# A change to a kernel

A Trainium2 kernel in Tile. Each change is traced through the code before it is run; then its result is given, and at the end why.

## The inputs

The reference program's inputs, by name, type and shape:

~~~text
x: float32 [128, 64, 128]
adj: float32 [128, 64, 64]
L0_gnn_widths: float32 [20]
L0_gnn_offsets: float32 [20]
L0_gnn_w_in2f: float32 [128, 128]
L0_gnn_fw1: float32 [20, 128]
L0_gnn_fb1: float32 [128]
L0_gnn_fw2: float32 [128, 128]
L0_gnn_fb2: float32 [128]
L0_gnn_ow1: float32 [128, 128]
L0_gnn_ob1: float32 [128]
L0_gnn_ow2: float32 [128, 128]
L0_gnn_ob2: float32 [128]
L1_gnn_W1: float32 [128, 64]
L1_gnn_b1: float32 [128]
L1_gnn_W2: float32 [128, 128]
L1_gnn_b2: float32 [128]
L1_gnn_Wa: float32 [128, 128]
L1_gnn_Wd1: float32 [128, 128]
L1_gnn_bd1: float32 [128]
L1_gnn_Wd2: float32 [128, 128]
L1_gnn_bd2: float32 [128]
L2_gnn_W0: float32 [128, 128]
L2_gnn_b0: float32 [128]
L2_gnn_W1: float32 [128, 128]
L2_gnn_b1: float32 [128]
L2_gnn_W2: float32 [128, 128]
L2_gnn_b2: float32 [128]
L3_gnn_W: float32 [128, 128]
L3_gnn_b: float32 [128]
~~~

## The kernel

This version passes the check below. Parts that the changes do not touch are left out, as marked.

~~~python
from collections import deque
from itertools import chain
from contextlib import ExitStack, nullcontext
import numpy as np
import concourse.bass as bass
import concourse.tile as tile
from concourse import mybir
from concourse.masks import make_identity
from concourse._compat import with_exitstack
F32 = mybir.dt.float32
AF = mybir.ActivationFunctionType
ALU = mybir.AluOpType
AX = mybir.AxisListType
PSUM = bass.MemoryType.PSUM
DRAM = bass.MemoryType.DRAM
P = 128
A = 64
EDGES = A * A
C = 128
CUTOFF = 5.0
NG0 = 20
NG1 = 64
LN_EPS = 1e-5
GCN_EPS = 1e-6
MAGIC = 1.5 * 2.0**23
PI = float(np.pi)
TINY = float(np.finfo(np.float32).tiny)
# ... lines 28 to 31 left out
CAPS = (
# ... lines 33 to 45 left out
LOW = ((22, 22, 22, 21, 21, 22, 21, 20), (25, 25, 25, 25, 24, 24, 24, 23))
EVEN = tuple(tuple(sum(c) for c in caps) for caps in CAPS)
ODD = tuple(
    tuple(sum(c) - c[0] + low for c, low in zip(caps, lows)) for caps, lows in zip(CAPS, LOW)
)
BASES = tuple(
    tuple((sum(c[1:]),) + tuple(sum(c[1:r]) for r in range(1, 8)) for c in caps) for caps in CAPS
)
GSLOTS = tuple(tuple(4 * (a + b) for a, b in zip(*both)) for both in zip(EVEN, ODD))
CHUNKS = tuple(tuple(n // 3 for n in sizes) for sizes in GSLOTS)
MAX_SLOTS, MAX_CHUNK = max(map(max, GSLOTS)), max(map(max, CHUNKS))
ROUNDS = (5, 4, 4, 4, 4, 3, 3, 3)
FAR = -1e30
X_LIMIT = 40.0
def offsets1():
    spacing = np.float32(CUTOFF) / np.float32(NG1 - 1)
    return np.append(np.arange(NG1 - 1, dtype=np.float32) * spacing, np.float32(CUTOFF))
@with_exitstack
def dense_stack(ctx: ExitStack, tc: tile.TileContext, t: dict, out: bass.AP):
    nc = tc.nc
    x, adj = t["x"], t["adj"]
    NB = x.shape[0]
    NP = NB // 2
    GS = 4
    const = ctx.enter_context(tc.tile_pool(name="const", bufs=1))
    dram = ctx.enter_context(tc.tile_pool(name="scratch", bufs=1, space=DRAM))
    edge = ctx.enter_context(tc.tile_pool(name="edge", bufs=3))
    work = ctx.enter_context(tc.tile_pool(name="work", bufs=2))
    node = ctx.enter_context(tc.tile_pool(name="node", bufs=2))
    ps_x = ctx.enter_context(tc.tile_pool(name="ps_x", bufs=2, space=PSUM))
    ps_w = ctx.enter_context(tc.tile_pool(name="ps_w", bufs=2, space=PSUM))
    ps_n = ctx.enter_context(tc.tile_pool(name="ps_n", bufs=2, space=PSUM))
    def dram_ap(ap, offset, dims):
        return bass.AP(tensor=ap.tensor, offset=ap.offset + offset, ap=dims)
    def load_matrix(name, rows=C, queue=nc.scalar):
        w = const.tile([rows, C], F32, name=f"w_{name}")
        queue.dma_start(w, t[name])
        return w
    def load_column(name, queue=nc.scalar):
        b = const.tile([P, 1], F32, name=f"c_{name}")
        queue.dma_start(b, t[name].rearrange("(p o) -> p o", o=1))
        return b
    def load_row(name, times=1, queue=nc.scalar):
        b = const.tile([1, times * C], F32, name=f"r_{name}")
        queue.dma_start(b, dram_ap(t[name], 0, [[0, 1], [0, times], [1, C]]))
        return b
    def loads(n):
        layer, b = divmod(n, NB)
        groups = 4 if layer == 0 else 2
        span, rows = EDGES // groups, P // groups
        d = edge.tile([P, span], F32, tag="d", name=f"d_{n}")
# ... lines 97 to 101 left out
        w = edge.tile([P, EDGES], F32, tag="w", name=f"w_{n}")
        nc.sync.dma_start(w, dram_ap(weight_dram[layer], b * EDGES, [[0, P], [1, EDGES]]))
        return d, w
    ident = const.tile([P, P], F32, name="ident")
    make_identity(nc, ident)
    ones = const.tile([1, P], F32, name="ones")
    nc.vector.memset(ones, 1.0)
    neg_half = const.tile([P, NP], F32, name="neg_half")
    nc.gpsimd.memset(neg_half, -0.5)
    half_pi = const.tile([P, 1], F32, name="half_pi")
    nc.vector.memset(half_pi, PI / 2)
    x_all = const.tile([P, NP, C], F32, name="x_all")
# ... lines 114 to 116 left out
    rc_dram = dram.tile([NB, EDGES], F32, name="rc_dram")
    a2_dram = dram.tile([NB, EDGES], F32, name="a2_dram")
# ... lines 119 to 121 left out
    for q in range(4):
        cut = slice(q * 1024, (q + 1) * 1024)
        dd = work.tile([NB, 1024], F32, tag="a", name=f"rc_d{q}", bufs=3)
        nc.sync.dma_start(dd, adj_rows[:, cut])
        r = work.tile([NB, 1024], F32, tag="h", name=f"rc_r{q}")
# ... lines 127 to 132 left out
        rc = work.tile([NB, 1024], F32, tag="p", name=f"rc_{q}")
# ... lines 134 to 140 left out
    def act(*args, **kw):
        nonlocal n_act
        n_act += 1
        with tc.issue_after(table.ins) if n_act <= 400 else nullcontext():
            return nc.scalar.activation(*args, **kw)
    neg_off = [const.tile([P, 1], F32, name=f"neg_off{i}") for i in range(2)]
    coeff0 = const.tile([P, 1], F32, name="coeff0")
    width0 = const.tile([P, 1], F32, name="width0")
    fw1 = const.tile([P, 4, C], F32, name="fw1")
# ... lines 150 to 154 left out
        at = slice(32 * q, 32 * q + NG0)
# ... lines 156 to 165 left out
    w1t = const.tile([P, 2, C], F32, name="w1t")
    nc.gpsimd.memset(w1t, 0.0)
    def filter_layer(layer):
        win, w2, b1, b2, o1, c1, o2, c2 = (
            ("L0_gnn_w_in2f", "L0_gnn_fw2", "L0_gnn_fb1", "L0_gnn_fb2")
            + ("L0_gnn_ow1", "L0_gnn_ob1", "L0_gnn_ow2", "L0_gnn_ob2")
            if layer == 0
            else ("L1_gnn_WaT", "L1_gnn_W2T", "L1_gnn_b1", "L1_gnn_b2")
            + ("L1_gnn_Wd1T", "L1_gnn_bd1", "L1_gnn_Wd2T", "L1_gnn_bd2")
# ... lines 175 to 194 left out
        p["nb1"] = const.tile([P, 1], F32, name=f"nb1_{layer}")
        nc.vector.tensor_scalar(p["nb1"], p["b1"], -1.0, None, ALU.mult)
        u = ps_n.tile([P, 512], F32, tag="n", name=f"shift_{layer}")
        nc.tensor.matmul(u[:, 0:1], lhsT=p["w2"], rhs=p["b1"], start=True, stop=True)
        p["b2s"] = const.tile([P, 1], F32, name=f"b2s_{layer}")
# ... lines 200 to 205 left out
    def late_constants():
# ... lines 207 to 214 left out
        a_all = g["a"] = const.tile([P, NP, A], F32, name="a_all")
# ... lines 216 to 219 left out
        eye = const.tile([P, A], F32, name="eye")
        nc.vector.tensor_add(eye, ident[:, 0:A], ident[:, A : 2 * A])
        deg = const.tile([P, NP], F32, name="deg")
# ... lines 223 to 227 left out
        g["dinv2"] = const.tile([P, NP], F32, name="dinv2")
        g["dinv3"] = const.tile([P, NP], F32, name="dinv3")
        some = const.tile([P, NP], F32, name="some")
# ... lines 231 to 237 left out
        for i in (2, 3):
            g[f"blk{i}"] = const.tile([P, GS, P], F32, name=f"blk{i}")
            nc.gpsimd.memset(g[f"blk{i}"], 0.0)
            yield
    def layernorm(y, dst, n, name):
        stats = node.tile([P, n, 6], F32, tag=f"st{n}", name=f"st_{name}")
        mv = node.tile([P, n, 2], F32, tag=f"mv{n}", name=f"mv_{name}")
# ... lines 245 to 248 left out
        rstd = node.tile([P, n], F32, tag=f"rs{n}", name=f"rs_{name}")
# ... lines 250 to 259 left out
    def node_before(layer, p):
        w = layers[layer]
        tp = ps_n.tile([P, 512], F32, tag="n", name=f"xT_{layer}_{p}")
        nc.tensor.transpose(tp[:, 0:P], x_all[:, p, :], ident)
        xt = node.tile([P, P], F32, tag="xt", name=f"xt_{layer}_{p}")
        nc.vector.tensor_copy(xt, tp[:, 0:P])
        yield
        yp = ps_n.tile([P, 512], F32, tag="n", name=f"yT_{layer}_{p}")
        nc.tensor.matmul(yp[:, 0:P], lhsT=w["win"], rhs=xt, start=True, stop=True)
        y = node.tile([P, P], F32, tag="y", name=f"y_{layer}_{p}", bufs=3)
# ... lines 270 to 272 left out
    def node_after(layer, p, agg):
        w = layers[layer]
        u = ps_n.tile([P, 512], F32, tag="n", name=f"u_{layer}_{p}")
# ... lines 276 to 278 left out
        a = node.tile([P, P], F32, tag="na", name=f"na_{layer}_{p}")
        act(a, u[:, 0:P], AF.Abs, bias=w["c1"])
        h = node.tile([P, P], F32, tag="nh", name=f"nh_{layer}_{p}")
# ... lines 282 to 289 left out
        o = ps_n.tile([P, 512], F32, tag="n", name=f"o_{layer}_{p}")
        nc.tensor.matmul(o[:, 0:P], lhsT=ones, rhs=w["c2"], start=True, stop=False)
        nc.tensor.matmul(o[:, 0:P], lhsT=h, rhs=w["o2"], start=False, stop=True)
        y = node.tile([P, 1, C], F32, tag="ny", name=f"ny_{layer}_{p}")
# ... lines 294 to 296 left out
    def elu(ps, bias, name, twice=False):
        m = node.tile([P, 512], F32, tag="em", name=f"em_{name}")
        r = node.tile([P, 512], F32, tag="er", name=f"er_{name}")
# ... lines 300 to 310 left out
    def graph_convs(k):
        pairs = slice(k * GS, (k + 1) * GS)
        xs = x_all[:, pairs, :]
        def bank(name):
            ps = ps_n.tile([P, 512], F32, tag="n", name=f"{name}_{k}")
            return ps, ps.rearrange("p (s c) -> p s c", s=GS)
        def normal(i):
# ... lines 318 to 328 left out
            nT = node.tile([P, GS, P], F32, tag=f"nT{i}", name=f"nT{i}_{k}")
# ... lines 330 to 332 left out
        def times(name, lhs, rhs):
            flat, ps = bank(name)
            for s in range(GS):
                nc.tensor.matmul(ps[:, s, :], lhsT=lhs(s), rhs=rhs(s), start=True, stop=True)
            y = node.tile([P, GS, P], F32, tag="gy", name=f"gy_{name}_{k}")
            nc.vector.tensor_copy(y, ps)
            return y
        def biased(name, bias, lhs, rhs):
            flat, ps = bank(name)
            nc.tensor.matmul(flat, lhsT=ones, rhs=bias, start=True, stop=False)
            for s in range(GS):
                nc.tensor.matmul(ps[:, s, :], lhsT=lhs(s), rhs=rhs(s), start=False, stop=s == GS - 1)
            return ps
# ... lines 346 to 349 left out
        xt = node.tile([P, 512], F32, tag="gxt", name=f"gxt_{k}")
# ... lines 351 to 364 left out
        z = node.tile([P, GS, C], F32, tag="gz", name=f"gz2_{k}")
# ... lines 366 to 372 left out
        z = node.tile([P, GS, C], F32, tag="gz", name=f"gz3_{k}")
# ... lines 374 to 379 left out
    half = const.tile([P, 1], F32, name="half")
    nc.vector.memset(half, 0.5)
    neg_one = const.tile([P, 1], F32, name="neg_one")
    nc.vector.memset(neg_one, -1.0)
    def gaussians(n, d):
        w = layers[n // NB]
        act(d, d, AF.Square, bias=w["off"])
        act(d, d, AF.Exp, scale=w["coeff"])
    def halves(layer, k, weights, agg):
        if layer == 0:
            q, h = 2 * (k // 2), k % 2
            at = [(q + j, 512 * h) for j in range(2)]
            wv = weights.rearrange("f (q h e) -> f q h e", q=4, h=2)[:, q : q + 2, h, :]
            av = agg.rearrange("f (q h i) -> f q h i", q=4, h=2)[:, q : q + 2, h, :]
        else:
            at = [(j, 512 * k) for j in range(2)]
            wv = weights.rearrange("f (q c e) -> f q c e", q=2, c=4)[:, :, k, :]
            av = agg.rearrange("f (q c i) -> f q c i", q=2, c=4)[:, :, k, :]
        return at, wv, av
    def weigh(n, k, y, weights):
        v = weights[:, k * 1024 : (k + 1) * 1024].rearrange("f (i j) -> f i j", j=A)
        o = (n % 2) * A
        nc.gpsimd.tensor_tensor(
            v, v, y[:, o : o + A].unsqueeze(1).to_broadcast([P, 16, A]), ALU.mult
        )
    def filter_in(c):
        w = c["w"]
        ps = ps_x.tile([P, 2, 512], F32, tag="x", name=f"px_{c['id']}")
        for j, (group, col) in enumerate(c["at"]):
            nc.tensor.matmul(
                ps[:, j, :], lhsT=w["w1"][:, group, :], rhs=c["d"][:, col : col + 512],
                start=True, stop=True,
            )
        a = work.tile([P, 2, 512], F32, tag="a", name=f"a_{c['id']}", bufs=3)
        act(a, ps, AF.Abs, bias=w["b1"])
        act(a, a, AF.Exp, scale=-1.0)
        act(a, a, AF.Ln, scale=0.5, bias=half)
        c["ps"], c["a"] = ps, a
    def hidden(c):
        c["h"] = work.tile([P, 2, 512], F32, tag="h", name=f"h_{c['id']}")
        nc.vector.scalar_tensor_tensor(c["h"], c["ps"], c["w"]["nb1"], c["a"], ALU.max, ALU.add)
    def filter_out(c):
        c["pw"] = []
        for j in range(2):
            pw = ps_w.tile([P, 512], F32, tag="w", name=f"pw_{c['id']}_{j}")
            nc.tensor.matmul(pw, lhsT=c["w"]["w2"], rhs=c["h"][:, j, :], start=True, stop=True)
            c["pw"].append(pw)
    def message(c):
        m = work.tile([P, 2, 512], F32, tag="p", name=f"m_{c['id']}")
        for j in range(2):
            nc.vector.scalar_tensor_tensor(
                m[:, j, :], c["pw"][j], c["w"]["b2s"], c["wv"][:, j, :], ALU.add, ALU.mult
            )
        c["m"] = m
    def collect(c):
        nc.vector.tensor_reduce(
            c["av"], c["m"].rearrange("f q (i j) -> f q i j", j=A), AX.X, ALU.add
        )
        if c["done"] is not None:
            background.append(c["done"])
    urgent, background = deque(), deque([late_constants()])
    def run(queue, n):
        while queue and n:
            try:
                next(queue[0])
                n -= 1
            except StopIteration:
                queue.popleft()
    N = 2 * NB
# ... lines 449 to 453 left out
    def then(layer, p, agg):
        yield from node_after(layer, p, agg)
        if layer == 1 and p % GS == GS - 1:
            background.append(graph_convs(p // GS))
    def advance(c, ready, wide):
        if wide is not None:
            message(wide)
        if ready is not None:
            hidden(ready)
        if c is not None:
            filter_in(c)
        if ready is not None:
            filter_out(ready)
        if wide is not None:
            collect(wide)
    past = [None] * 3
    agg = None
    for n in range(N):
# ... lines 472 to 476 left out
        if b % 2 == 0:
            agg = node.tile([P, 2, A], F32, tag="agg", name=f"agg_{layer}_{p}")
# ... lines 479 to 498 left out
def sparse_stack(ctx: ExitStack, tc: tile.TileContext, t: dict, out: bass.AP, flag):
    nc = tc.nc
    x, adj = t["x"], t["adj"]
    NB = x.shape[0]
    NP = NB // 2
    GS = 4
    PACE = 4
    GROUPS = [[slice(GS * q, GS * (q + 1)) for q in range(NP // GS)]]
    GROUPS.append(GROUPS[0][2:] + [slice(0, 4), slice(4, 6), slice(6, 7), slice(7, 8)])
    NS = NP // 8
    const = ctx.enter_context(tc.tile_pool(name="sconst", bufs=1))
    dram = ctx.enter_context(tc.tile_pool(name="sscratch", bufs=1, space=DRAM))
    edge = ctx.enter_context(tc.tile_pool(name="sedge", bufs=2))
    ps_n = ctx.enter_context(tc.tile_pool(name="sps_n", bufs=2, space=PSUM))
    def pair_at(n):
        return n // NP, (n + 8 * (n // NP)) % NP
    def in_order(first, last, engines):
# ... lines 516 to 522 left out
        for ins in block[start:stop]:
            if ins.engine not in names:
                continue
            if ins.engine in last_of:
                tc.add_manual_dep(
# ... lines 528 to 534 left out
    ident = const.tile([P, P], F32, name="ident")
    make_identity(nc, ident)
    ones = const.tile([P, P], BF16, name="ones")
    nc.gpsimd.memset(ones, 1.0)
    neg_half = const.tile([P, NP], F32, name="neg_half")
    nc.gpsimd.memset(neg_half, -0.5)
    half_pi = const.tile([P, 1], F32, name="half_pi")
    nc.vector.memset(half_pi, PI / 2)
    half = const.tile([P, 1], F32, name="half")
    nc.vector.memset(half, 0.5)
    one = const.tile([P, 1], F32, name="one")
    nc.vector.memset(one, 1.0)
    ln_eps = const.tile([P, 1], F32, name="ln_eps")
    nc.vector.memset(ln_eps, LN_EPS)
    neg_one = const.tile([P, 1], F32, name="neg_one")
    nc.vector.memset(neg_one, -1.0)
    row_i = const.tile([P, 5], I32, name="row_i")
# ... lines 552 to 558 left out
    columns = const.tile([P, P], F32, name="columns")
    column_i = const.tile([P, P], I32, name="column_i")
    nc.gpsimd.iota(column_i, pattern=[[1, P]], base=0, channel_multiplier=0)
    nc.vector.tensor_copy(columns, column_i)
    row = const.tile([P, 5], F32, name="row")
    nc.vector.tensor_copy(row, row_i)
    near = row[:, 3:4]
    a_all = const.tile([P, NP, A + 1], F32, name="a_all")
    adj_sorted = dram.tile([NB, A, A], F32, name="adj_sorted")
    x_sorted = [dram.tile([NB, n * C], F32, name=f"x_sorted{k}") for k, n in enumerate((48, 16))]
    x_all = const.tile([P, NP, C], F32, name="x_all")
# ... lines 570 to 581 left out
    key_of = const.tile([P, 2], F32, name="key_of")
# ... lines 583 to 586 left out
    def dram_ap(ap, offset, dims):
        return bass.AP(tensor=ap.tensor, offset=ap.offset + offset, ap=dims)
    def load_matrix(name, rows=C):
        w = const.tile([rows, C], F32, name=f"w_{name}")
        nc.scalar.dma_start(w, t[name])
        return w
    def column(name):
        return t[name].rearrange("(p o) -> p o", o=1)
    def load_column(name):
        b = const.tile([P, 1], F32, name=f"c_{name}")
        nc.scalar.dma_start(b, column(name))
        return b
    def load_terms(name):
        b = const.tile([1, C], F32, name=f"r_{name}")
        nc.scalar.dma_start(b, t[name].rearrange("(o p) -> o p", o=1))
        yield
        part_ = const.tile([1, 3, C], BF16, name=f"p_{name}")
# ... lines 604 to 608 left out
        terms = const.tile([P, GS, C], BF16, name=f"t_{name}")
# ... lines 610 to 613 left out
    def load_rows(name):
        b = const.tile([P, C], F32, name=f"b_{name}")
        nc.scalar.dma_start(b, dram_ap(t[name], 0, [[0, P], [1, C]]))
        return b
    neg_off = [const.tile([P, 1], F32, name=f"neg_off{i}") for i in range(2)]
    coeff0 = const.tile([P, 1], F32, name="coeff0")
    width0 = const.tile([P, 1], F32, name="width0")
    fw1 = const.tile([P, 3, C], F32, name="fw1")
# ... lines 622 to 628 left out
        at = slice(A * b, A * b + 3 * NG0)
# ... lines 630 to 632 left out
    table = const.tile([NB, 2, A], F32, name="table")
    places = [given[:, 2, :], const.tile([NB, A], F32, name="place1")]
    rows_on = const.tile([NB, A], F32, name="rows_on")
    odd = const.tile([P, 5], F32, name="odd")
    nc.gpsimd.memset(odd, 0.0)
    found = const.tile([P, 2, NS], F32, name="found")
    def run(queue, n):
        held = None
        while queue and n:
            try:
                held = next(queue[0])
                n -= 1
            except StopIteration:
                queue.popleft()
        return held
    def wait_steps(n):
        yield from (None for _ in range(n))
    def count(v, pool, total):
        w = pool.tile([NB, A, A - 2], BF16, tag="m", name="halves")
        n, first = A, 0
        while n > 2:
            n //= 2
            to = w[:, :, first : first + n]
            nc.vector.tensor_add(to, v[:, :, 0:n], v[:, :, n : 2 * n])
            v, first = to, first + n
            yield from wait_steps(n // 8)
        nc.vector.tensor_add(total, v[:, :, 0], v[:, :, 1])
    def rank(i, number, pool):
        key = const.tile([NB, A], F32, name=f"key{i}")
        nc.vector.scalar_tensor_tensor(key, number, float(A), order, ALU.mult, ALU.add)
        before = pool.tile([NB, A, A], BF16, tag="m", name=f"before{i}")
# ... lines 664 to 671 left out
        r_i = const.tile([NB, A], I32, name=f"r_i{i}")
        nc.vector.tensor_copy(r_i, key)
        p_i = const.tile([NB, A], I32, name=f"p_i{i}")
        q_i = const.tile([NB, A], I32, name=f"q_i{i}")
        def bits(to, low, high):
            nc.vector.tensor_scalar(p_i, r_i, 3, low, ALU.bitwise_and, ALU.logical_shift_left)
            nc.vector.tensor_scalar(q_i, r_i, 4, high, ALU.bitwise_and, ALU.logical_shift_left)
            nc.vector.tensor_tensor(p_i, p_i, q_i, ALU.bitwise_or)
            nc.vector.tensor_scalar(q_i, r_i, 3, None, ALU.logical_shift_right)
            nc.vector.tensor_tensor(p_i, p_i, q_i, ALU.bitwise_or)
            nc.vector.tensor_copy(to, p_i)
# ... lines 683 to 688 left out
    def crowded(i, number):
        over = big(f"over{i}", 9 * A).rearrange("g (r i) -> g r i", r=9)
        nc.vector.tensor_tensor(
            over, number.unsqueeze(1).to_broadcast([NB, 9, A]),
            caps[:, i, :].unsqueeze(2).to_broadcast([NB, 9, A]), ALU.is_gt,
        )
        crowd = const.tile([NB, 9], F32, name=f"crowd{i}")
        nc.vector.tensor_reduce(crowd, over, AX.X, ALU.add)
        nc.vector.tensor_tensor(crowd, crowd, most, ALU.is_gt)
        nc.vector.tensor_reduce(odd[:, 3 + i : 4 + i], crowd, AX.X, ALU.add)
    tie = const.tile([NB, A], I32, name="tie")
    nc.gpsimd.iota(tie, pattern=[[-1, A]], base=A - 1, channel_multiplier=0)
    order = const.tile([NB, A], F32, name="order")
    nc.vector.tensor_copy(order, tie)
    caps = const.tile([NB, 2, 9], F32, name="caps")
    caps_row = const.tile([1, NS, 2, 9], F32, name="caps_row")
    caps_dram = dram.tile([1, NS * 18], F32, name="caps_dram")
    most = const.tile([NB, 9], F32, name="most")
# ... lines 707 to 711 left out
    with (
        tc.tile_pool(name="count", bufs=2) as pre,
        tc.tile_pool(name="count_ps", bufs=1, space=PSUM) as ps_pre,
    ):
        entries = pre.tile([NB, A, A], F32, name="entries", bufs=1)
        some = pre.tile([NB, A, A], BF16, name="some", bufs=1)
        within = pre.tile([NB, A, A], BF16, name="within", bufs=1)
# ... lines 719 to 723 left out
        for into, at in x_parts:
# ... lines 725 to 728 left out
        total = const.tile([NB, 1], F32, name="total")
        nc.vector.tensor_reduce(total, given[:, 0:2, :], AX.XY, ALU.add)
        nc.vector.tensor_scalar(total, total, key_of[:, 0:1], key_of[:, 1:2], ALU.mult, ALU.add)
        keys = pre.tile([P, P], F32, name="keys", bufs=1)
        nc.vector.tensor_scalar(keys, ident, total, None, ALU.mult)
        keys_ps = ps_pre.tile([P, P], F32, name="keys_ps")
# ... lines 735 to 740 left out
        to = const.tile([NB, 1], U32, name="graph_to")
# ... lines 742 to 752 left out
        below = pre.tile([NB, A * A], BF16, name="below", bufs=1)
# ... lines 754 to 756 left out
    work = ctx.enter_context(tc.tile_pool(name="swork", bufs=2))
    node = ctx.enter_context(tc.tile_pool(name="snode", bufs=2))
    ps_x = ctx.enter_context(tc.tile_pool(name="sps_x", bufs=1, space=PSUM))
    ps_g = ctx.enter_context(tc.tile_pool(name="sps_g", bufs=1, space=PSUM))
    ps_w = ctx.enter_context(tc.tile_pool(name="sps_w", bufs=1, space=PSUM))
    compacting = ctx.enter_context(ExitStack())
    cpt = compacting.enter_context(tc.tile_pool(name="scompact", bufs=1))
    rings, blocks = [], {}
    fence, latest, kind = None, None, None
    def act(out_, in_, func, **kw):
        nonlocal fence, latest, kind
        now = func == AF.Sin
        if kind is None or now != kind:
# ... lines 770 to 774 left out
            kind = now
        with tc.issue_after(fence.ins) if fence is not None else nullcontext():
            latest = nc.scalar.activation(out_, in_, func, **kw)
        return latest
    codes = [const.tile([P, A], F32, name=f"code{i}") for i in range(2)]
    code_dram = [dram.tile([NB, A], BF16, name=f"code_dram{i}") for i in range(2)]
    index = const.tile([P, NP], U32, name="index")
    at_row = const.tile([P, NP], U32, name="at_row")
    place_of = const.tile([P, 8], F32, name="place_of")
    def goes_first():
        nc.vector.tensor_scalar(codes[0], places[0], row[:, 2:3], None, ALU.add)
        tp = ps_n.tile([P, 512], F32, tag="n", name="goes_first")
        nc.tensor.transpose(tp[0:A, 0:P], codes[0], ident)
        by_pair = tp[0:A, 0:P].rearrange("i (p b) -> i p b", b=2)
        for b in range(2):
            nc.vector.tensor_copy(place_of[b * A : (b + 1) * A, :], by_pair[:, 0:8, b])
    def goes_to(i):
        if i == 0:
            sorted_ = ps_n.tile([P, 512], F32, tag="n", name="sorted")[:, 0 : 3 * A]
# ... lines 794 to 799 left out
        tp = ps_n.tile([P, 512], F32, tag="n", name=f"goes_t{i}")
        nc.tensor.transpose(tp[0:A, 0:P], rows_on if i else codes[0], ident)
        by_pair = tp[0:A, 0:P].rearrange("i (p b) -> i p b", b=2)
        for b in range(2):
            to = slice(b * A, (b + 1) * A)
            nc.vector.tensor_copy(a_all[to, :, A] if i else index[to, :], by_pair[:, :, b])
        code = const.tile([P, A], BF16, name=f"code_b{i}")
# ... lines 807 to 810 left out
    def find_rows():
        tp = ps_n.tile([P, 512], F32, tag="n", name="graphs")
        nc.tensor.matmul(tp[:, 0:P], lhsT=row_wide, rhs=place_on, start=True, stop=True)
        by_pair = tp[:, 0:P].rearrange("i (p b) -> i p b", b=2)
        row_f = spare[:, 5 * P : 5 * P + NP]
        for b in range(2):
            half_ = slice(b * A, (b + 1) * A)
            nc.vector.tensor_scalar(
                row_f[half_], by_pair[half_, :, b], float(A), near[half_], ALU.mult, ALU.add
            )
        nc.vector.tensor_copy(at_row, row_f)
    perm0 = dram.tile([8, P, A], F32, name="perm0")
    perm = [perm0[p] for p in range(8)]
    perm += [dram.tile([P, A + (p > 15)], F32, name=f"perm{p}") for p in range(8, NP)]
    perm_again = [dram.tile([P, A + 1], F32, name=f"perm_again{p}") for p in range(16)]
    rows1 = [dram.tile([16 * A, 2, 40], F32, name=f"rows{s}") for s in range(NS)]
    slots = {
        (layer, name): [dram.tile([16, GSLOTS[layer][s]], dt, name=f"{name}{layer}_dram{s}") for s in range(NS)]
# ... lines 829 to 832 left out
    def part(s):
        return slice(8 * s, 8 * (s + 1))
    def big(name, n=640):
        return cpt.tile([P, 640], F32, tag="big", name=name, bufs=8)[:, 0:n]
    def scatter(into, rows, at):
        nc.gpsimd.indirect_dma_start(
            out=into, out_offset=bass.IndirectOffsetOnAxis(ap=at, axis=0),
            in_=rows, in_offset=None,
        )
    def permuted(s, again=False):
# ... lines 843 to 848 left out
        for k in range(moved + lag * (moved > 0)):
# ... lines 850 to 852 left out
            if k >= lag:
                for h in range(2):
                    at = slice(64 * h + 8 * (k - lag), 64 * h + 8 * (k - lag + 1))
                    from_ = into[k - lag].rearrange("(q h r) j -> h q r j", h=2, r=8)[h]
                    nc.sync.dma_start(ad[at, :, 0:wide], from_)
            yield
        if s == 0 and not again:
            goes_first()
            flat = ps_x.tile([P, 2, 512], F32, tag="x", name="permuted0")[:, 0, :]
# ... lines 862 to 878 left out
    def goes_on(s):
        goes[s] = cpt.tile([P, 8], U32, tag="goes", name=f"goes{s}", bufs=3)
        nc.vector.tensor_scalar(goes[s], permuted_rows[s][:, :, A], row[:, 4:5], None, ALU.add)
    def pack(layer, s, d, j):
        caps, bases = CAPS[layer][s], BASES[layer][s]
        even, odds = EVEN[layer][s], ODD[layer][s]
        def packed(name, dt):
            tile_ = cpt.tile([P, max(EVEN[layer])], dt, tag=f"{name}{layer}", name=f"{name}{layer}_{s}")
            return tile_[:, 0:even]
        dc, jc = packed("dc", F32), packed("jc", BF16)
        for r in range(8):
            to = slice(bases[r], bases[r] + caps[r])
            engine = nc.vector if layer + s == 0 and r % 2 else nc.gpsimd
            if layer == 0:
                engine.tensor_scalar(dc[:, to], d[:, r, 0 : caps[r]], -CUTOFF, None, ALU.max)
# ... lines 894 to 897 left out
        def store(name, tile_):
            for h, size in enumerate((even, odds)):
                to = dram_ap(slots[layer, name][s], h * even, [[even + odds, 64], [1, size]])
                nc.sync.dma_start(to, tile_[64 * h : 64 * (h + 1), 0:size])
        store("d", dc)
        for r in range(8):
            to = slice(bases[r], bases[r] + caps[r])
            nc.gpsimd.tensor_copy(jc[:, to], j[:, r, 0 : caps[r]])
        store("j", jc)
        w = packed("w", F32)
        if layer == 0:
            def sine():
                act(w, dc, AF.Sin, bias=half_pi, scale=PI / (2 * CUTOFF))
# ... lines 911 to 924 left out
    def spread_out(work, ahead, every):
        for n, _ in enumerate(work):
            if n % every == 0:
                next(ahead, None)
            yield
        yield from ahead
    def compact(s):
        ahead = iter(())
        if 0 < s < NS - 1:
            ahead = chain(permuted(s + 1), load_x(s + 1))
        if 0 < s < NS - 2:
            load_a(s + 2)
        yield from spread_out(nearest(s), ahead, 2 * PACE)
    def nearest(s):
# ... lines 939 to 941 left out
        comb = cpt.tile([P, 640], F32, name="comb0") if s == 0 else big(f"comb{s}")
        comb = comb.rearrange("p (r a k) -> p r a k", r=8, a=2)
        top = comb[:, :, 0, :]
        at = cpt.tile([P, 8, 40], U16, tag="at", name=f"at{s}", bufs=2)
# ... lines 946 to 949 left out
        same = big(f"same{s}")
# ... lines 951 to 955 left out
        for k in range(max(ROUNDS)):
            n, more = (sum(rounds > k + i for rounds in ROUNDS) for i in range(2))
            cut = slice(8 * k, 8 * (k + 1))
            for r in range(n):
                nc.vector.max(out=top[:, r, cut], in_=av[:, r, :])
# ... lines 961 to 1002 left out
        rows = big(f"rows{s}").rearrange("p (r a k) -> p r a k", r=8, a=2)
# ... lines 1004 to 1007 left out
    def spread_again(s, comb):
        yield from permuted(s, True)
        yield from wait_steps(4)
        goes_on(s)
        yield from spread(s, comb)
    def bounded():
# ... lines 1014 to 1016 left out
        ):
            w1 = big(f"w1_{i}", C)[0:k]
            nc.sync.dma_start(w1, t[w])
            b1 = const.tile([P, 1], F32, name=f"b1_{i}")
# ... lines 1021 to 1023 left out
        for i, (w1, b1) in enumerate(loaded):
# ... lines 1025 to 1027 left out
            u = ps_n.tile([P, 512], F32, tag="n", name=f"sum_{i}")
# ... lines 1029 to 1032 left out
    def settle():
        odds = const.tile([P, 3], F32, name="odds")
        edges = const.tile([P, 1], F32, name="edges")
# ... lines 1036 to 1041 left out
        u = ps_n.tile([P, 512], F32, tag="n", name="odd_sum")
        nc.tensor.matmul(u[0:1, 0:3], lhsT=one, rhs=odds, start=True, stop=True)
        sums_ = const.tile([1, 3], F32, name="odd_sums")
# ... lines 1045 to 1048 left out
    def loads(n, engine=nc.sync):
        yield_, late = later_loads(n, engine)
        late()
        return yield_
    def later_loads(n, engine=nc.sync):
# ... lines 1054 to 1056 left out
        at = (p % 8) * 2 * size
        assert (layer, s) in stored, "slots are read before they are written"
        d = edge.tile([P, MAX_SLOTS], F32, tag="d", name=f"d_{n}", bufs=3)
        j = edge.tile([P, MAX_SLOTS], BF16, tag="j", name=f"j_{n}")
        w = edge.tile([P, MAX_SLOTS], F32, tag="w", name=f"w_{n}")
        def load(to, name, first, n):
            (engine if name == "d" else nc.sync).dma_start(to, dram_ap(slots[layer, name][s], first, [[0, to.shape[0]], [1, n]]))
        third = size // 3
        d = d[:, 0 : size if layer else third]
        for b in range(2):
            rows, first = slice(A * b, A * (b + 1)), at + b * size
            if layer == 1:
                load(d[rows], "d", first, size)
# ... lines 1070 to 1072 left out
        def late():
            for b in range(2):
                rows, first = slice(A * b, A * (b + 1)), at + b * size
                load(j[rows, 0:size], "j", first, size)
                load(w[rows, 0:size], "w", first, size)
        return (d, j, w), late
    def load_a(s):
        a_pairs = (adj_sorted if s else adj).rearrange("(p b) i j -> (b i) p j", b=2)
        nc.sync.dma_start(a_all[:, part(s), 0:A], a_pairs[:, part(s), :])
    def load_x(s):
        for k, (first, last_) in enumerate(((0, 48), (48, A))):
            from_ = x_sorted[k].rearrange("(p b) (n c) -> b n p c", b=2, c=C)
            for b in range(2):
                at = slice(b * A + first, b * A + last_)
                nc.sync.dma_start(x_all[at, part(s), :], from_[b, :, part(s), :])
                yield
# ... lines 1089 to 1095 left out
    w1t = const.tile([P, C], F32, name="w1t")
    def filter_layer(layer):
        win, w2, b1, b2, o1, c1, o2, c2 = (
            ("L0_gnn_w_in2f", "L0_gnn_fw2", "L0_gnn_fb1", "L0_gnn_fb2")
            + ("L0_gnn_ow1", "L0_gnn_ob1", "L0_gnn_ow2", "L0_gnn_ob2")
# ... lines 1101 to 1104 left out
        if layer == 1:
            for g in range(2):
                at = slice(64 * g, 64 * g + NG1)
                nc.scalar.dma_start(w1t[at, :], t["L1_gnn_W1T"])
                nc.scalar.dma_start(neg_off[1][at, :], column("neg_offsets"))
        return dict(
# ... lines 1111 to 1116 left out
            win=load_matrix(win),
            w2=load_matrix(w2),
            o1=load_matrix(o1),
            c1=load_column(c1),
            o2=load_matrix(o2),
            c2=load_rows(c2),
        )
    layers = [filter_layer(0), filter_layer(1)]
# ... lines 1125 to 1128 left out
    g["W3"] = load_matrix("L3_gnn_WT")
    run(deque([permuted(0)]), -1)
    goes_to(0)
    find_rows()
    for s in (1, 2):
        load_a(s)
    def bank(name, n=GS):
        ps = ps_n.tile([P, 512], F32, tag="n", name=name)[:, 0 : n * P]
        return ps, ps.rearrange("p (s c) -> p s c", s=n)
    def by_pair(v):
        return v.rearrange("p (s c) -> p s c", c=P)
    def lane(q):
        return q % 2 if GROUPS[1][q].stop - GROUPS[1][q].start == GS else q
    def tiled(name, n, q):
        tag = f"c{q % 2}" if n == GS else f"c_{q}"
        return rings[0].tile([P, n * P], F32, tag=tag, name=f"{name}_{q}", bufs=4)
    def once(name, n, q):
        if n < GS and rings:
            return tiled(name, n, q)
        return node.tile([P, GS * P], F32, tag=name, name=f"{name}_{q}", bufs=1)[:, 0 : n * P]
    def layernorm(y, dst, n, name):
        stats = node.tile([P, GS, 6], F32, tag="st", name=f"st_{name}")[:, 0:n]
        mv = node.tile([P, GS, 2], F32, tag="mv", name=f"mv_{name}")[:, 0:n]
# ... lines 1152 to 1156 left out
        rstd = node.tile([P, GS], F32, tag="rs", name=f"rs_{name}")[:, 0:n]
# ... lines 1158 to 1171 left out
    def node_before(layer, q):
        w = layers[layer]
        name = f"{layer}_{q}"
        xs = x_all[:, GROUPS[layer][q], :]
        n = xs.shape[1]
        flat, ps = bank(f"xT_{name}", n)
# ... lines 1178 to 1180 left out
        xt = node.tile([P, 512], F32, tag="xt", name=f"xt_{name}", bufs=1)[:, 0 : n * P]
        act(xt, flat, AF.Copy)
        nc.gpsimd.tensor_tensor(xs, xs, w["c2"].unsqueeze(1).to_broadcast([P, n, C]), ALU.add)
        yield
        flat, ps = bank(f"y_{name}", n)
# ... lines 1186 to 1190 left out
        y = node.tile([P, n, C], F32, tag=f"y{n}", name=f"ys_{name}", bufs={GS: 3, 2: 1, 1: 2}[n])
# ... lines 1192 to 1195 left out
    g0 = const.tile([P, 1], F32, name="g0")
# ... lines 1197 to 1199 left out
    u = ps_n.tile([P, 512], F32, tag="n", name="zero_x")
    nc.tensor.matmul(u[:, 0:1], lhsT=fw1[0:32, 0, :], rhs=g0[0:32], start=True, stop=True)
    h0 = const.tile([P, 1], F32, name="h0")
    act(h0, u[:, 0:1], AF.Exp, bias=w["b1"])
    act(h0, h0, AF.Ln, scale=0.5, bias=half)
    u = ps_n.tile([P, 512], F32, tag="n", name="zero_w")
    nc.tensor.matmul(u[:, 0:1], lhsT=w["w2"], rhs=h0, start=True, stop=True)
    run(deque([node_before(0, 0)]), -1)
    for into, (from_, _) in zip(x_sorted, x_parts):
        scatter(into[:, :], from_, to)
    run(deque([compact(0)]), -1)
    zero_filter = const.tile([P, 1], F32, name="zero_filter")
    nc.vector.tensor_add(zero_filter, u[:, 0:1], w["b2"])
    def late_constants():
        yield from load_terms("L3_gnn_b")
        eye = const.tile([P, A], F32, name="eye")
        nc.vector.tensor_add(eye, ident[:, 0:A], ident[:, A : 2 * A])
        deg = const.tile([P, NP], F32, name="deg")
# ... lines 1218 to 1224 left out
        g["dinv2"] = const.tile([P, NP], F32, name="dinv2")
        g["dinv3"] = const.tile([P, NP], F32, name="dinv3")
        some = const.tile([P, NP], F32, name="some")
# ... lines 1228 to 1237 left out
    zblk = const.tile([P, GS, P], F32, name="zblk")
    nc.gpsimd.memset(zblk, 0.0)
    def zero_share(q, agg):
        n = agg.shape[1]
        rows = zero_rows.pop(q)
        for b in range(2):
            at = slice(b * A, (b + 1) * A)
            nc.vector.tensor_scalar(zblk[at, :, at], rows[at], 0.0, None, ALU.is_equal)
        yield
        _, ps = bank(f"zT_{q}", n)
        for s in range(n):
            nc.tensor.transpose(ps[:, s, :], zblk[:, s, :], ident)
        yield True
        zt = by_pair(once("zt", n, q))
        act(zt, ps, AF.Copy)
        yield
        _, ps = bank(f"zs_{q}", n)
        y = feats[0, q]
        for s in range(n):
            nc.tensor.matmul(ps[:, s, :], lhsT=y[:, s, :], rhs=zt[:, s, :], start=True, stop=True)
        yield True
        nc.vector.scalar_tensor_tensor(agg, ps, zero_filter, agg, ALU.mult, ALU.add)
        yield
    def load_nodes(layer, q):
        first, n = GROUPS[layer][q].start, GROUPS[layer][q].stop - GROUPS[layer][q].start
        codes = node.tile([P, GS * P], BF16, tag="cb", name=f"cb_{layer}_{q}")[:, 0 : n * P]
        nc.sync.dma_start(codes, dram_ap(code_dram[layer], first * P, [[0, P], [1, n * P]]))
        node_codes[layer, q] = codes
        if layer == 0:
            rows = node.tile([P, GS, A], F32, tag="zr", name=f"zr_{q}")
            for s in range(GS):
                nc.sync.dma_start(rows[:, s, :], perm[first + s][:, 0:A])
            zero_rows[q] = rows
    zero_rows, node_codes = {}, {}
    def node_after(layer, q, agg):
# ... lines 1273 to 1278 left out
        elif q < len(GROUPS[1]) - 1:
            yield
# ... lines 1281 to 1310 left out
        y = by_pair(once("ny", n, q))
        xs = x_all[:, GROUPS[layer][q], :]
        nc.vector.tensor_add(y, ps, xs)
        yield
# ... lines 1315 to 1336 left out
    def scaled(i, q):
        pairs, blk = GROUPS[1][q], blocks[lane(q)]
        dinv = g[f"dinv{i}"]
        for h in range(2):
            at = slice(h * A, (h + 1) * A)
            nc.gpsimd.tensor_tensor(
                blk[at, :, at], a_all[at, pairs, 0:A],
                dinv[at, pairs].unsqueeze(2).to_broadcast([A, blk.shape[1], A]), ALU.mult,
            )
    def normal(i, q, nT):
        pairs, blk = GROUPS[1][q], blocks[lane(q)]
        n = blk.shape[1]
        _, ps = bank(f"nT{i}_{q}", n)
        for s in range(n):
            nc.tensor.transpose(ps[:, s, :], blk[:, s, :], ident)
        yield True
        dinv = g[f"dinv{i}"][:, pairs]
        nc.vector.tensor_mul(nT, ps, dinv.unsqueeze(2).to_broadcast([P, n, P]))
    def copy(to, ps, q):
        act(to, ps, AF.Copy)
    normals = {}
    def normals_of(q):
        for i in (2, 3):
            scaled(i, q)
            yield from wait_steps(4)
            at = GROUPS[1][q].start - GS
            nT = small[i][:, at : at + blocks[q].shape[1], :]
            yield from normal(i, q, nT)
            yield
            normals[i, q] = nT
    def graph_convs(q):
        pairs = GROUPS[1][q]
        xs = x_all[:, pairs, :]
        n = xs.shape[1]
        def times(name, lhs, rhs):
            _, ps = bank(f"{name}_{q}", n)
            for s in range(n):
                nc.tensor.matmul(ps[:, s, :], lhsT=lhs(s), rhs=rhs(s), start=True, stop=True)
            yield True
            y = by_pair(tiled(f"gy_{name}", n, q))
            copy(y, ps, q)
            yield
            return y
        if n == GS:
            scaled(2, q)
            yield from wait_steps(2)
# ... lines 1383 to 1424 left out
        flat, ps = bank(f"o3_{q}", n)
        nc.tensor.matmul(
            flat, lhsT=ones, rhs=g["b3"][:, 0:n, :].rearrange("i s c -> i (s c)"),
            start=True, stop=False,
        )
        for s in range(n):
            nc.tensor.matmul(ps[:, s, :], lhsT=y3[:, s, :], rhs=g["W3"], start=False, stop=s == n - 1)
        yield True
        z = by_pair(tiled("gz3", n, q))
# ... lines 1434 to 1441 left out
    def store_rows(pairs, z):
        for s, p in enumerate(range(pairs.start, pairs.stop)):
            scatter(out_rows, z[:, s, :], at_row[:, p : p + 1])
            yield
    def gaussians(n, step):
        d, w = slot_data[n][0], layers[n // NP]
        if step == 0:
            act(d, d, AF.Square, scale=-1.0, bias=w["off"])
        else:
            act(d, d, AF.Exp, scale=w["coeff"])
    def one_hot(n):
        _, j, wt = slot_data[n]
        layer, p = pair_at(n)
        size = GSLOTS[layer][p // 8]
        hots[n] = edge.tile([P, MAX_SLOTS], F32, tag="hot", name=f"hot_{n}")
        nc.vector.scalar_tensor_tensor(
            hots[n][:, 0:size], j[:, 0:size], near, wt[:, 0:size], ALU.is_equal, ALU.mult
        )
    def filter_in(c):
        w, k, n = c["w"], c["k"], c["size"]
        d = slot_data[c["n"]][0]
        ps = ps_x.tile([P, 2, 512], F32, tag="x", name=f"px_{c['id']}")
        for b in range(2):
            rows = slice(A * b, A * (b + 1))
            w1, col = (w["w1"][rows, k, :], 0) if w["layer"] == 0 else (w["w1"][rows, :], k * n)
            nc.tensor.matmul(
                ps[:, b, 0:n], lhsT=w1, rhs=d[rows, col : col + n], start=True, stop=True
            )
        h = work.tile([P, 2, MAX_CHUNK], F32, tag="h", name=f"h_{c['id']}", bufs=3)
        c["h"] = h[:, :, 0:n]
        act(c["h"], ps[:, :, 0:n], AF.Exp, bias=w["b1"])
    def softplus(c):
        act(c["h"], c["h"], AF.Ln, scale=0.5, bias=half)
    def filter_out(c):
        ps = ps_w.tile([P, 2, 512], F32, tag="w", name=f"pw_{c['id']}")
        c["pw"] = ps[:, :, 0 : c["size"]]
        for b in range(2):
            nc.tensor.matmul(
                c["pw"][:, b, :], lhsT=c["w"]["w2"], rhs=c["h"][:, b, :], start=True, stop=True
            )
    def gather(c):
        ps = ps_g.tile([P, 2, 512], F32, tag="g", name=f"pg_{c['id']}")
        n = c["size"]
        at = slice(c["k"] * n, (c["k"] + 1) * n)
        y = feats[c["at"]][:, c["s"], :]
        for b in range(2):
            rows = slice(A * b, A * (b + 1))
            nc.tensor.matmul(
                ps[:, b, 0:n], lhsT=y[rows, :], rhs=hots[c["n"]][rows, at],
                start=True, stop=True,
            )
        g_ = work.tile([P, 2, MAX_CHUNK], F32, tag="g", name=f"g_{c['id']}")
        c["g"] = g_[:, :, 0:n]
        act(c["g"], ps[:, :, 0:n], AF.Copy)
    def message(c):
        n, k, size = c["n"], c["k"], c["size"]
        if k == 0:
            m = work.tile([P, 2 * MAX_SLOTS], F32, tag="m", name=f"m_{n}")
            messages[n] = m[:, 0 : 6 * size].rearrange("f (b k) -> f b k", b=2)
        at = slice(k * size, (k + 1) * size)
        nc.vector.scalar_tensor_tensor(
            messages[n][:, :, at], c["pw"], c["w"]["b2"], c["g"], ALU.add, ALU.mult
        )
        if k == 2:
            sums.append(slot_sums(c, messages.pop(n)))
    def slot_sums(c, m):
        (layer, q), s = c["at"], c["s"]
# ... lines 1509 to 1511 left out
        if s == 0:
            n = GROUPS[layer][q].stop - GROUPS[layer][q].start
            agg = node.tile([P, GS, P], F32, tag="agg", name=f"agg_{layer}_{q}")
            aggs[layer, q] = agg[:, 0:n]
# ... lines 1516 to 1528 left out
        if s == agg.shape[1] - 1:
            if layer == 1 and s < GS - 1:
                last[q].append(node_after(layer, q, agg))
            else:
                nodes.append(node_after(layer, q, agg))
    befores, nodes, convs, sums = deque(), deque(), (deque(), deque()), deque()
    small_groups, small = range(NP // GS - 1, len(GROUPS[1])), {}
    at_end = range(NP // GS - 2, len(GROUPS[1]))
    last = {q: deque() for q in small_groups}
    stores = deque()
# ... lines 1539 to 1556 left out
    N = 2 * NP
    slot_data[0] = loads(0, nc.scalar)
    slot_data[1] = loads(1)
    run(deque([permuted(1)]), -1)
    run(deque([load_x(1)]), -1)
    nc.sync.dma_start(caps_dram, caps_row.rearrange("o s i r -> o (s i r)"))
    nc.sync.dma_start(
# ... lines 1564 to 1569 left out
    def ahead(n):
        layer, p = pair_at(n + GS)
        for q, group in enumerate(GROUPS[layer]):
            if group.start == p:
                befores.append(node_before(layer, q))
    owing = None
    def slot(queue):
        nonlocal owing
        before, owing = owing, None
        held = run(queue, 1)
        if before is not None and before is not queue:
            run(before, 1)
        if held:
            owing = queue
# ... lines 1584 to 1587 left out
    for i in range(3 * N + 2):
        n, k = divmod(i, 3)
        c, c1, c2 = None, *past
        run(sums, (1, 4, 4)[k])
        run(early, 9 if i < 18 else (PACE - 2, PACE + 1, PACE + 1)[k] if i < 3 * (NP - 8) else 7)
        run(side, min(2, len(side)))
        run(stores, 1)
        if i == 3 * (NP + 5):
            assert not early and not side and not convs[0], "edges are still to be gathered"
            compacting.close()
            rings.append(ctx.enter_context(tc.tile_pool(name="srings", bufs=4)))
            for q in (0, 1, *small_groups):
                group = GROUPS[1][q]
                blocks[q] = rings[0].tile(
                    [P, group.stop - group.start, P], F32, name=f"blocks{q}", bufs=1
                )
                nc.gpsimd.memset(blocks[q], 0.0)
            small[2] = by_pair(node.tile([P, GS * P], F32, tag="zt", name="small2", bufs=1))
            small[3] = zblk
        if n < N:
            layer, p = pair_at(n)
            q = next(q for q, group in enumerate(GROUPS[layer]) if group.start <= p < group.stop)
            c = dict(
                id=f"{n}_{k}", n=n, k=k, s=p - GROUPS[layer][q].start, at=(layer, q), w=layers[layer],
                size=CHUNKS[layer][p // 8],
            )
            if k == 0:
                if n + GS < N:
                    ahead(n)
                if n + 2 < N:
                    slot_data[n + 2], late = later_loads(n + 2)
                if c["s"] == min(2, len(range(NP)[GROUPS[layer][q]]) - 1):
                    load_nodes(layer, q)
                if n > 0:
                    one_hot(n)
                if layer == 1 and c["s"] == 0 and q in last:
                    last[q].append(normals_of(q))
            if k == 1 and n + 2 < N:
                late()
            filter_in(c)
        if c1 is not None:
            gather(c1)
        if c is not None:
            softplus(c)
            if k == 2 and sines:
                sines.popleft()()
        slot(nodes)
        if k == 1 and befores:
            slot(befores)
        for queue in last.values():
            slot(queue)
        if c2 is not None:
            filter_out(c2)
            message(c2)
        if convs[0]:
            slot(convs[0])
        if k < 2 and n + 1 < N:
            gaussians(n + 1, k)
        slot(convs[1])
        for queue in last.values():
            slot(queue)
        past = [c, c1]
    run(sums, -1)
    while nodes or convs[0] or convs[1] or any(last.values()) or stores:
        for queue in (*last.values(), nodes, *convs):
            slot(queue)
        run(stores, 1)
    in_order(before_loop, block[-1], (nc.tensor, nc.scalar, nc.vector, nc.gpsimd, nc.sync))
@with_exitstack
def tile_gnn_stack(ctx: ExitStack, tc: tile.TileContext, t: dict, out: bass.AP):
    nc = tc.nc
    keep = ctx.enter_context(tc.tile_pool(name="keep", bufs=1))
    flag = keep.tile([1, 1], I32, name="flag")
    sparse_stack(tc, t, out, flag)
    general = nc.values_load(flag[0:1, 0:1], min_val=0, max_val=P)
    with tc.If(general > 0):
        dense_stack(tc, t, out)
_TRANSPOSED = ["L1_gnn_W1", "L1_gnn_W2", "L1_gnn_Wa", "L1_gnn_Wd1", "L1_gnn_Wd2", "L3_gnn_W"]
def kernel(**inputs):
# ... lines 1667 to 1672 left out
    given["neg_offsets"] = -offsets1()
    nc = _bacc.Bacc("TRN2", target_bir_lowering=False, num_devices=1)
    arrays, t = {}, {}
    for name, a in given.items():
        a = np.ascontiguousarray(a)
        arrays[f"in_{name}_dram"] = a
        t[name] = nc.dram_tensor(
            f"in_{name}_dram", a.shape, mybir.dt.from_np(a.dtype), kind="ExternalInput"
        ).ap()
    out = nc.dram_tensor("out_0_dram", given["x"].shape, F32, kind="ExternalOutput").ap()
# ... lines 1683 to 1687 left out
~~~

## The check

Each version is built for the chip and then run in the instruction-level simulator with its race detector on. The run must end, and the outputs must be finite and agree with the reference within bounds. A version can fail by a data race, a semaphore race, a deadlock, NaN or inf, wrong values, a read of memory that it has not written, or a refusal by the build. The simulator fills memory that was never written with NaN and refuses most reads of bytes that still belong to an earlier tile. Tile gives a tile its slot at its first write; tiles of one tag take their slots in the order in which the code first writes them, while other ready work may be reordered; a deadlock over slots is found when the kernel is built. The race detector takes semaphore waits and drains, with what follows from them, as order. Queue order serves between TensorE's matmuls and transposes, except in the row-tile case below; on another engine it does not order a compute instruction's write after an earlier compute instruction's read, whatever the distance. It also counts as data races, when nothing orders them, two engines on one PSUM bank and 32-partition quadrant, reads included; two matmuls from different row tiles of one tiling mode into one bank and quadrant; and two Pool instructions in which different Q7 cores both read or both write the same 16 partitions, the cores being counted from each operand's start partition. A wait on an engine's compute instruction covers its earlier compute instructions. Most reads of SBUF or PSUM bytes last written under another tensor's name are refused, padding included.

## Change 1, to the kernel above

~~~diff
--- before.py
+++ after.py
@@ -1475,9 +1475,11 @@
     def filter_out(c):
         ps = ps_w.tile([P, 2, 512], F32, tag="w", name=f"pw_{c['id']}")
         c["pw"] = ps[:, :, 0 : c["size"]]
-        for b in range(2):
+        for h, b, first_ in ((0, 0, True), (1, 1, True), (1, 0, False), (0, 1, False)):
+            rows = slice(A * h, A * (h + 1))
             nc.tensor.matmul(
-                c["pw"][:, b, :], lhsT=c["w"]["w2"], rhs=c["h"][:, b, :], start=True, stop=True
+                c["pw"][:, b, :], lhsT=c["w"]["w2"][rows, :], rhs=c["h"][rows, b, :],
+                start=first_, stop=not first_,
             )
     def gather(c):
         ps = ps_g.tile([P, 2, 512], F32, tag="g", name=f"pg_{c['id']}")
~~~

### Trace

1. The diff has one hunk, in `filter_out` of `sparse_stack`. Two matmuls with K = 128 become four with K = 64. It touches the PSUM tile `pw_{id}` (pool `sps_w`, tag "w", shape `[P, 2, 512]` F32), the partition halves of `c["w"]["w2"]` and `c["h"]`, and the `start`/`stop` flags. No tile, tag, pool or semaphore line is added or removed.

2. Banks. `ps = ps_w.tile([P, 2, 512], F32, ...)` holds 2 × 512 × 4 = 4096 bytes per partition, which is two banks of 2 KiB. `c["pw"][:, 0, :]` lies in the first bank (call it X) and `c["pw"][:, 1, :]` in the second (Y). `lhsT` is `w2[rows, :]`, shape [64, 128], so M = 128 and every matmul writes all four quadrants of its bank. The column count is `size=CHUNKS[layer][p // 8]`; `CAPS` is left out, but the slice `ps[:, :, 0 : c["size"]]` is unchanged. PSUM use does not grow.

3. The loop by hand, with A = 64:
 - M1: h = 0, b = 0, rows 0:64, bank X, start=True, stop=False.
 - M2: h = 1, b = 1, rows 64:128, bank Y, start=True, stop=False.
 - M3: h = 1, b = 0, rows 64:128, bank X, start=False, stop=True.
 - M4: h = 0, b = 1, rows 0:64, bank Y, start=False, stop=True.
 These four are issued for every chunk. The first is `c2` at i = 2 (id `0_0`), because `past = [c, c1]` delays a chunk by two trips. The last is at i = 3N + 1. A middle trip differs only in `size` and layer.

4. Are the operands legal? `w2=load_matrix(w2)` is an SBUF tile `[C, C]`, and `h` is the SBUF tile `work.tile([P, 2, MAX_CHUNK], F32, tag="h", ...)`. In each matmul `lhsT` and `rhs` take the same `rows`, so both start at partition 0 or both at 64. The Trainium skill, "TensorE: Matmul & The Clock Gate", says the row tile position follows the start partition of those operands and may be 0, 32, 64 or 96. The output starts at partition 0 in PSUM with at most 512 columns. All four meet those rules.

5. Who writes the bytes read? `nc.scalar.dma_start(w, t[name])` fills all 128 rows of `w2`. `act(c["h"], ps[:, :, 0:n], AF.Exp, bias=w["b1"])` and then `softplus` write all 128 partitions of both b halves under the name `h_{id}`, two trips before `filter_out`. The new slices are subsets of those writes, so nothing unwritten is read.

6. Does one group's start clear the other's written-bits? M1 clears bank X on four quadrants, writes, and sets the bits of columns 0:size. M2 clears only the bank that holds its output, Y. M3 then finds the bits in X set and adds; M4 does the same in Y. Bank X ends as w2[0:64]ᵀh[0:64, 0] + w2[64:128]ᵀh[64:128, 0], the full contraction over 128 rows, and Y likewise for b = 1. Executed one at a time in issue order, the sums are right up to fp32 rounding.

7. Are the two writes into one bank ordered? M1 runs on the row tile at 0 and M3 on the row tile at 64, both 64 × 128, so one tiling mode. Both write the same bytes of bank X in all four quadrants. M2 (row tile 64) and M4 (row tile 0) meet the same way in bank Y. The Trainium skill, "PSUM — Partial Sum Buffer", states that different row tiles cannot access one bank at the same time, that software must synchronise them, and that such writes raise a collision error or give wrong sums. The four matmuls follow each other on TensorE with no other instruction between them. Tile gives two TensorE instructions on one tile queue order only, and the check does not accept queue order across row tiles. M2 standing between M1 and M3 is neither a wait nor a drain. M3's inputs come from ScalarE's `softplus` and a DMA, neither of which follows M1, so no wait on them implies that M1 has finished. The pair M1/M3 is unordered, and so is M2/M4.

8. How does this differ from the existing 64-row matmuls? In `filter_in` and `gather`, `rows = slice(A * b, A * (b + 1))` is paired with `ps[:, b, 0:n]`, so row tile b writes only bank b. The new loop separates h from b and sends both row tiles into each bank.

9. Remaining places. `message` reads `c["pw"]` on VectorE, and Tile makes that cross-engine read wait on the matmuls. With `bufs=1` in `sps_w`, the next chunk's M1 takes the slot after that read, so consecutive chunks stay apart and the slot order is as before. `in_order` is partly left out; its printed lines chain instructions per engine through `add_manual_dep`, and the dependency class is not printed, so nothing is taken from it.

10. Weighing. Build legality, written bytes, accumulation flags and slots all close. The open fault is step 7: two row tiles of one mode write one bank and quadrant with only queue order between them. It occurs on every schedule, first at i = 2 with M3 against M1 in `pw_0_0`. The forecast is a data race reported as a PSUM bank conflict.

Verdict before the run: it fails with a data race (chance of passing: 8 in 100).

### Result

The version failed with a data race.

~~~text
PsumBankConflict: PSUM bank conflict (core 0): PE WRITE(pw_0_0_942) and the earlier PE WRITE(pw_0_0_942) both use PSUM bank 6, partitions 0-31, and nothing orders them: the earlier instruction is PE instruction #38 and engine PE is only synchronized with PE instructions through #29. PSUM collision: two Tensor Engine matmuls from different row tiles (stationary operands at SBUF partitions 0 and 64, tiling mode 64x128) write the same PSUM bank quadrant (partitions 0-127 and 0-127) without ordering. The PE array runs different row tiles of one tiling mode concurrently; on trn2 this is NRT error 1004 (PSUM_COLLISION) at 4 or more fp32 columns per matmul and silently wrong sums at 1-2 columns.
Prior Instruction I-943 :  PE Matmult out=[dt.float32@pw_0_0_942_set:[[1024, 128], [1, 360]]] in=[dt.float32@h_0_0_885_set:[[840, 64], [1, 360]], dt.float32@w_L0_gnn_fw2_545_set:[[128, 64], [1, 128]]] start_tensor_calc=True stop_tensor_calc=False tile_size=(64, 128) tile_position=(0, 0) 
Current Instruction I-945 :  PE Matmult out=[dt.float32@pw_0_0_942_set:[[1024, 128], [1, 360]]] in=[dt.float32@h_0_0_885_set+53760:[[840, 64], [1, 360]], dt.float32@w_L0_gnn_fw2_545_set+8192:[[128, 64], [1, 128]]] start_tensor_calc=False stop_tensor_calc=True tile_size=(64, 128) tile_position=(64, 0) 
~~~

## Trying a fix

Step 7 found this fault: I-943 is its M1 (row tile 0, `start=True`) and I-945 its M3 (row tile 64), both writing bank 6 of `pw_0_0`, 360 columns, while PE is synchronized only through #29, short of M1 at #38. A repair must supply a cross-engine wait between the two pairs; all eight PSUM banks are taken, so separate banks are unavailable.

~~~diff
--- before.py
+++ after.py
@@ -1473,13 +1473,16 @@
     def softplus(c):
         act(c["h"], c["h"], AF.Ln, scale=0.5, bias=half)
+    def filter_half(c, step):
+        for b in range(2):
+            h = (b + step) % 2
+            rows = slice(A * h, A * (h + 1))
+            nc.tensor.matmul(
+                c["pw"][:, b, :], lhsT=c["w"]["w2"][rows, :], rhs=c["h"][rows, b, :],
+                start=True, stop=True,
+            )
     def filter_out(c):
         ps = ps_w.tile([P, 2, 512], F32, tag="w", name=f"pw_{c['id']}")
         c["pw"] = ps[:, :, 0 : c["size"]]
-        for h, b, first_ in ((0, 0, True), (1, 1, True), (1, 0, False), (0, 1, False)):
-            rows = slice(A * h, A * (h + 1))
-            nc.tensor.matmul(
-                c["pw"][:, b, :], lhsT=c["w"]["w2"][rows, :], rhs=c["h"][rows, b, :],
-                start=first_, stop=not first_,
-            )
+        filter_half(c, 0)
     def gather(c):
         ps = ps_g.tile([P, 2, 512], F32, tag="g", name=f"pg_{c['id']}")
@@ -1505,4 +1508,7 @@
             messages[n][:, :, at], c["pw"], c["w"]["b2"], c["g"], ALU.add, ALU.mult
         )
+        filter_half(c, 1)
+        nc.vector.tensor_mul(c["g"], c["pw"], c["g"])
+        nc.vector.tensor_add(messages[n][:, :, at], messages[n][:, :, at], c["g"])
         if k == 2:
             sums.append(slot_sums(c, messages.pop(n)))
~~~

VectorE reads the first pair's product before the second pair overwrites it, so M3 waits on that read, which waited on M1 and M2. The sum (first + b2)·g + second·g equals the former message. No tile or bank is added, and each half is a closed accumulation group. The main risk is the two added VectorE instructions per chunk meeting the manual ordering in left-out lines; since they are issued in dependency order, a pass is likely. Chance of passing: 84 in 100.

The patched version passed the check.

The pass confirms that the race is gone and that the split sums agree with the reference; the patched version was not run on a chip. The patch cures the fault and keeps the row split: opposite row tiles stay paired in separate banks, and a VectorE read that waits on the first pair, and on which the second pair waits, now stands between the two pairs. It gives up accumulation across the halves in PSUM, and any overlap of the two pairs. "A repair must supply a cross-engine wait" is too narrow: the check also takes a drain as order. The printed code shows no other place to mend.

## Why change 1 failed

The rule that decides the case is in the message and in the Trainium skill, "PSUM — Partial Sum Buffer": matmuls from different row tiles of one tiling mode may not write one bank and quadrant at once, and software must order them.

Before the change, each bank of `pw` took one matmul over all 128 rows, so no two row tiles met there. A chip would be harmed too: the skill and the message give error 1004 at four or more fp32 columns (not run on a chip).

The trace in hindsight. Step 7 decided it, in the chunk that step 3 placed at i = 2. The result settles the doubt of step 9: the partly left-out `in_order` supplied no accepted order between the pair. The build and run agree with step 4. Step 2 lacked `CAPS`; the message gives the column count. The accumulated sums of step 6 were not tested: the failing run stopped at the race, and the patched version closes each half as its own group and adds the halves on VectorE. The message does not name M2/M4; by the code that pair has the same fault, and the patched version orders it by the same read.

To carry over. When a change splits a matmul's contraction into partition halves that accumulate into one output, list the row tile and PSUM bank of each matmul. Two row tiles of one tiling mode on one bank and quadrant need a wait or drain between them; issuing another matmul in between is not order.
